# A change to a kernel

A Trainium2 kernel in raw Bass. Each change is traced through the code before it is run; then its result is given, and at the end why.

## The inputs

The reference program's inputs, by name, type and shape:

~~~text
L0_attn_hidden_states: float32 [4, 1024, 128]
L0_attn_Wq: float32 [128, 128]
L0_attn_bq: float32 [128]
L0_attn_Wk: float32 [8, 128]
L0_attn_Wv: float32 [8, 128]
L0_attn_bv: float32 [8]
L0_attn_Wo: float32 [128, 128]
L0_attn_bo: float32 [128]
L0_ffn_w_gate: int32 [384, 128]
L0_ffn_w_up: int32 [384, 128]
L0_ffn_w_down: int32 [128, 384]
L1_attn_Wq: float32 [128, 128]
L1_attn_bq: float32 [128]
L1_attn_Wk: float32 [128, 128]
L1_attn_bk: float32 [128]
L1_attn_Wv: float32 [128, 128]
L1_attn_bv: float32 [128]
L1_attn_Wo: float32 [128, 128]
L1_attn_bo: float32 [128]
L1_attn_beta: float32 [1]
L1_ffn_w_gate: int32 [384, 128]
L1_ffn_w_up: int32 [384, 128]
L1_ffn_w_down: int32 [128, 384]
~~~

## The kernel

This version passes the check below. Parts that the changes do not touch are left out, as marked.

~~~python
import numpy as np
import concourse.bass as bass
from concourse import mybir
from contextlib import ExitStack
F32 = mybir.dt.float32
BF16 = mybir.dt.bfloat16
I32 = mybir.dt.int32
ACT = mybir.ActivationFunctionType
ALU = mybir.AluOpType
AX = mybir.AxisListType
ds = bass.ds
B, T, D = 4, 1024, 128
P = 128
H0, HD = 16, 8
HID = 384
BLK = HID // P
NT = B * T // P
TPC = 4
CH = TPC * P
NC = B * T // CH
# ... lines 21 to 24 left out
HPG = H0 // HG
PAIRS = B * HG
UNITS = 2 * PAIRS
KT = T // P
GROUPS = KT * 2
A_STEPS = TPC * HPG
PROWS = 6 * HD
UP = 64
MROWS = 2
ARENA = 44 * CH
W_Q0, W_KV0, W_O0, W_Q1, W_K1, W_V1, W_O1 = range(7)
W_GATE, W_UP, W_DOWN = (7, 16), (10, 19), (13, 22)
NW = 25
def build(nc, x_in, wf_in, wi_in, vec_in, bo_in, out):
    ctx = ExitStack()
    with ctx:
        def sb(name, shape, dt=F32):
            return ctx.enter_context(nc.sbuf_tensor(name, shape, dt))
        def sem(name):
            return ctx.enter_context(nc.semaphore(name))
        q_near = nc.dram_tensor("q_near", [HD, 2, UNITS, HPG, CH], BF16, kind="Internal").ap()
        q_far = nc.dram_tensor("q_far", [HD, 2, UNITS, HPG, CH], BF16, kind="Internal").ap()
        k_near = nc.dram_tensor("k_near", [PAIRS, HD, 2, 2 * T], BF16, kind="Internal").ap()
        k_far = nc.dram_tensor("k_far", [PAIRS, HD, 2 * T], BF16, kind="Internal").ap()
        c_scr = nc.dram_tensor("c_scr", [PAIRS, 2, P, CH], F32, kind="Internal").ap()
        r_scr = nc.dram_tensor("r_scr", [PAIRS, 2, 4, 2, CH], F32, kind="Internal").ap()
        n_scr = nc.dram_tensor("n_scr", [PAIRS, P // HG, T], F32, kind="Internal").ap()
# ... lines 52 to 56 left out
        xres = sb("xres", [P, NT, D])
        xnT = sb("xnT", [P, B * T])
        wT = sb("wT", [P, NW, D])
# ... lines 60 to 63 left out
        ones_row = sb("ones_row", [MROWS, T], BF16)
        bo_b = sb("bo_b", [P, 2, D])
        cols = sb("cols", [P, 24])
        bq0c, kvbc, bq1c, bk1c, bv1c = (cols[:, n:n + 1] for n in range(5))
        bq1s, bk1s, be = (cols[:, n:n + 1] for n in range(5, 8))
# ... lines 69 to 76 left out
        probs = sb("probs", [P, 2, 4, CH])
        xn = probs[:, :, :, :].rearrange("p a b n -> p (a b n)").rearrange("p (n d) -> p n d", d=D)
        v_st = sb("v_st", [P, 2, KT, 2, 32])
        qa = sb("qa", [P, 2, HPG, CH], BF16)
        ka = sb("ka", [P, 2, T], BF16)
        qb = sb("qb", [P, 2, HPG, CH], BF16)
        kb = sb("kb", [P, 2, T], BF16)
        negmax = sb("negmax", [P, 2, 2, HPG, TPC])
        w_diff = sb("w_diff", [P, 2, D // 2])
        nm_turned = sb("nm_turned", [P, 2, 2, HPG * TPC])
        nm_parts = sb("nm_parts", [P, 2, 2, MROWS, HPG * TPC], BF16)
        ctx_raw = sb("ctx_raw", [P, 2, CH])
# ... lines 89 to 91 left out
        def carve(buffer, at):
            at = [at]
            def part(words):
                at[0] += words
                assert at[0] <= buffer.shape[-1], (at, buffer.shape)
                return buffer[:, at[0] - words:at[0]]
# ... lines 98 to 100 left out
        qf = part(NC * CH).rearrange("p (c t) -> p c t", c=NC)
        nat_words = part(NW * D)
        int_words = part(18 * D)
        w_int = int_words.bitcast(I32).rearrange("p (n d) -> p n d", d=D)
        kvT, k_rest = part(T), part(T)
        k_parts = part(3 * T // 2).bitcast(BF16).rearrange("p (n t) -> p n t", n=3)
        q_rest = part(2 * CH).rearrange("p (s t) -> p s t", s=2)
        q_parts = part(3 * CH).bitcast(BF16).rearrange("p (s n t) -> p s n t", s=2, n=3)
        kvT0 = qf[0:32, 2:4, :].rearrange("p c t -> p (c t)")
        k_parts0 = qf[0:32, 4:7, :].rearrange("p c t -> p (c t)").bitcast(BF16).rearrange("p (n t) -> p n t", n=3)
        k_rest0 = ctx_raw[0:32, :, :].rearrange("p u t -> p (u t)")
        y_sb = part(2 * CH).rearrange("p (s t) -> p s t", s=2)
        hid0 = nat_words[:, 0:2 * BLK * CH].rearrange("p (s n t) -> p s n t", s=2, n=BLK)
        silu0 = int_words[:, 0:2 * CH].rearrange("p (s t) -> p s t", s=2)
        up0 = part(2 * CH).rearrange("p (s t) -> p s t", s=2)
        spare = carve(xnT, 2 * T)
        ctx_in, rec_in = (spare(T)[0:P // HG].rearrange("p (u t) -> p u t", u=2) for _ in range(2))
        part = carve(arena, 0)
        def two(n=1):
            return part(2 * n * CH).rearrange("p (s n t) -> p s n t", s=2, n=n)[:, :, 0 if n == 1 else slice(0, n), :]
        hid1 = two(BLK)
        silu1, up1 = probs[:, 0, :, :], probs[:, 1, :, :]
# ... lines 123 to 130 stand in the diff
        def xnT1(b, n):
            at = b % 2 * T + n * CH
            return xnT[:, at:at + CH]
        ps = ctx.enter_context(nc.psum_tensor("ps", [P, 8, CH], F32))
        ident_ready = sem("ident_ready")
        consts_ready = sem("consts_ready")
        x_loaded = [sem(f"x_loaded{n}") for n in range(NC)]
        wf_loaded = [sem(f"wf_loaded{n}") for n in range(2)]
        wi_loaded = [sem(f"wi_loaded{n}") for n in range(2)]
        vec_loaded = sem("vec_loaded")
        bo_loaded = sem("bo_loaded")
        kb_ones = sem("kb_ones")
# ... lines 143 to 171 left out
        max_taken = sem("max_taken")
# ... lines 173 to 175 left out
        b_scores = sem("b_scores")
        exp_done = sem("exp_done")
        pv_done = sem("pv_done")
        ctx_taken = sem("ctx_taken")
        ctx_stored = [sem(f"ctx_stored{n}") for n in range(2)]
        sums_in = sem("sums_in")
        rsum_ready = sem("rsum_ready")
        rsum_stored = sem("rsum_stored")
        ctx_loaded = sem("ctx_loaded")
        ctx_n_ready = sem("ctx_n_ready")
        ctx_n_stored = sem("ctx_n_stored")
        gu_done = [sem(f"gu_done{n}") for n in range(2)]
        gu_taken = [sem(f"gu_taken{n}") for n in range(2)]
        h_ready = [sem(f"h_ready{n}") for n in range(2)]
        y_done = [sem(f"y_done{n}") for n in range(2)]
        y_taken = sem("y_taken")
        x_added = [sem(f"x_added{n}") for n in range(2)]
        cn_loaded = sem("cn_loaded")
        proj_done = sem("proj_done")
        proj_added = sem("proj_added")
        ln_step = sem("ln_step")
        xn1_ready = sem("xn1_ready")
        x1_turned = sem("x1_turned")
        xnT1_ready = sem("xnT1_ready")
        x1_biased = sem("x1_biased")
        qk1_done = sem("qk1_done")
        v1_done = sem("v1_done")
        sig_ready = sem("sig_ready")
        kv_ready = sem("kv_ready")
        scans = sem("scans")
        ones_ready = sem("ones_ready")
        pair_ready = sem("pair_ready")
        den_step = sem("den_step")
# ... lines 209 to 214 left out
        def wait(eng, s, count):
            if not isinstance(count, int) or count > 0:
                eng.wait_ge(s, count)
# ... lines 218 to 227 left out
        def order_a():
# ... lines 229 to 233 left out
            for n in range(UNITS * GROUPS):
                steps.append([None, None])
                for half in range(2):
                    u, at = divmod(n, GROUPS)
                    if u and (at, half) == (1, 0):
                        lo, hi = slots[a % 2]
                        old = ctx_bank[-1]
                        if abs(old - hi) == 1 and a < ALL_A:
                            ctx_bank.append(lo)
                            slots[a % 2], moved[u] = sorted((old, hi)), a
                        elif abs(old - lo) == 1 and a < ALL_A:
# ... lines 245 to 248 left out
                    elif a < ALL_A:
# ... lines 250 to 252 left out
            assert a == ALL_A and ctx_bank[-1] == LAST_CTX, ctx_bank
# ... lines 254 to 260 left out
            tt, h = divmod(s, HPG // 2)
            return HPG // 2 * part + h, tt
        def parts(b, tc):
            if (b, tc) == (B - 1, 1):
                return slice(0, TPC // 2), slice(TPC // 2, TPC)
            return (slice(0, TPC),)
        def is_first(b):
            return isinstance(b, int) and b == 0
        def y_bank(part):
            return ONES_BANK if part == slice(0, TPC // 2) else Y_BANK
        def is_last(b):
            return isinstance(b, int) and b == B - 1
# ... lines 273 to 285 stand in the diff
            src, parts = nm_turned[:, par, part, :], nm_parts[:, par, part, :, :]
            eng.wait_ge(negmax_turned, j + 1)
            wait(eng, m_in[par][part], 16 * M_LOADS * (u // 2))
            ops.tensor_copy(parts[:, 0, :], src).then_inc(nm_step, 1)
            eng.wait_ge(nm_step, MROWS * j + 1)
            ops.tensor_tensor(parts[:, 1, :], src, parts[:, 0, :], ALU.subtract).then_inc(nm_step, 1)
        def split_q(eng, c, step):
            s = c % 2
            parts = q_parts[:, s, :, :]
            if step == 0:
                eng.wait_ge(q_f32, c + 1)
                for g in range(HG):
                    wait(eng, q_stored[s][g], 64 * (c // 2))
            wait(eng, q_step, 4 * c + step)
            if step in (0, 2):
                dst, src = parts[:, step // 2, :], (qf[:, c, :], q_rest[:, s, :])[step // 2]
                copy = nc.scalar.copy if c >= SPLIT_FROM else nc.vector.tensor_copy
                copy(dst, src).then_inc(q_step, 1)
            else:
                dst, src, part = ((q_rest[:, s, :], qf[:, c, :], parts[:, 0, :]),
                                  (parts[:, 2, :], q_rest[:, s, :], parts[:, 1, :]))[step // 2]
                subtract = nc.gpsimd.tensor_tensor if c >= SPLIT_FROM else nc.vector.tensor_tensor
                subtract(dst, src, part, ALU.subtract).then_inc(q_step, 1)
        def split_k(eng, n, step):
            src, parts, rest = ((kvT0, k_parts0, k_rest0), (kvT, k_parts, k_rest))[n]
# ... lines 311 to 313 left out
            if step in (0, 2):
                copy = (nc.vector.tensor_copy, nc.scalar.copy)[n]
                copy(parts[:, 1 + step // 2, :], (src, rest)[step // 2][:, :]).then_inc(k_split[n], 1)
            else:
                dst, a, b = ((rest[:, :], src[:, :], parts[:, 1, :]),
# ... lines 319 to 321 left out
        def store_q(eng, c, g):
            b, tc = divmod(c, 2)
            rows = slice(HPG * HD * g, HPG * HD * (g + 1))
            eng.wait_ge(q_step, 4 * c + 4)
            u = 2 * (HG * b + g) + tc
            for scr, j, m in ((q_near, 0, 0), (q_near, 1, 1), (q_far, 0, 0), (q_far, 1, 2)):
                dst = scr[:, j, u, :, :].rearrange("d h t -> h d t")
                eng.dma_start(dst, q_parts[rows, tc, m, :]).then_inc(q_stored[tc][g], 16)
        @block.sync
        def _(sp):
            for c in range(NC):
                sp.dma_start(xres[:, c * TPC:(c + 1) * TPC, :],
                             x_in.rearrange("b t d -> (b t) d")[c * CH:(c + 1) * CH, :]
                             .rearrange("(n p) d -> p n d", p=P)).then_inc(x_loaded[c], 16)
            def store_k(b, g, stored):
                rows = k_parts[32 * b:32 * b + HD, :, :] if b else k_parts0[0:HD, :, :]
                near = rows[:, 1:3, :].rearrange("p n t -> p (n t)").unsqueeze(1).broadcast_to([HD, 2, 2 * T])
                sp.dma_start(k_near[HG * b + g, :, :, :], near).then_inc(stored, 16)
                sp.dma_start(k_far[HG * b + g, :, :], rows[:, 0:2, :].rearrange("p n t -> p (n t)")).then_inc(stored, 16)
            def stacks(q_dst, k_dst, low, i, par):
                qn = qn_rd[:, ds(2 * i + par, 1), :].broadcast_to([2 * HD, 2, HPG * CH])
# ... lines 343 to 350 left out
            def load_a(i, par):
                u = 2 * i + par
                moves = stacks(qa, ka, UP, i, par)
                wait(sp, a_scores, A_STEPS * (u - 1))
                for dst, src in moves:
                    sp.dma_start(dst, src).then_inc(a_in[par], 16)
            def load_b(i, par):
                u = 2 * i + par
                moves = stacks(qb, kb, 0, i, par)
                wait(sp, pv_done, GROUPS * (u - 1))
                for dst, src in moves:
                    sp.dma_start(dst, src).then_inc(b_in[par], 16)
# ... lines 363 to 366 left out
            def load_m(i, par, part):
                j = 2 * (2 * i + par) + part
                sp.wait_ge(nm_step, MROWS * (j + 1))
                for p in range(MROWS):
                    for blk in range(MBLK):
                        dst = qb[PROWS + p:PROWS + p + 1, par, :, :].rearrange("p h (n b c) -> p (h n) b c", b=MBLK, c=32)
                        at = 32 * blk
                        sp.dma_start(dst[:, HALF_A * part:HALF_A * (part + 1), blk, :],
                                     nm_parts[at:at + HALF_A, par, part, p, :]).then_inc(m_in[par][part], 16)
# ... lines 376 to 380 left out
            def load_sums(p):
                src = c_scr[ds(p, 1), :, :, :]
                src = bass.AP(tensor=c_scr.tensor, offset=src.offset + 16 * CH,
                              ap=[[32 * CH, 8], [64, 16], [1, 64]])
                address(sp, src)
                for n in range(2):
                    sp.wait_ge(ctx_stored[n], 16 * (p + 1))
                sp.dma_start(sums[:, :], src).then_inc(sums_in, 16)
# ... lines 389 to 393 left out
            def load_ctx(p):
                moves = []
                for par in range(2):
                    for s in range(2):
                        rows = slice(32 * s, 32 * s + 32)
                        moves.append((ctx_in[rows, par, :], c_rd[ds(p, 1), par, :, 8 * s:8 * s + 8, :].squeeze(0)))
                        moves.append((rec_in[rows, par, :], r_scr[ds(p, 1), par, :, s, :].squeeze(0).unsqueeze(1)
                                      .broadcast_to([4, HD, CH])))
                address(sp, *(src for _, src in moves))
                sp.wait_ge(rsum_stored, 16 * (p + 1))
                wait(sp, ctx_n_stored, 16 * p)
                for dst, src in moves:
                    sp.dma_start(dst, src).then_inc(ctx_loaded, 16)
# ... lines 407 to 412 left out
            for par in range(2):
                sp.dma_start(kb[PROWS:PROWS + MROWS, par, :], ones_row[:, :]).then_inc(kb_ones, 16)
# ... lines 415 to 442 left out
                load_m(0, 0, c - 4)
            sp.wait_ge(q_stored[0][1], 64)
            load_a(1, 0)
            for c in range(STORED_FIRST, NC):
                for g in range(HG):
                    store_q(sp, c, g)
            sp.wait_ge(k_stored[1], 32 * (B - 1) * HG)
            for tc in range(2):
                for g in range(HG):
                    sp.wait_ge(q_stored[tc][g], 64 * B)
            def load_cn(b):
                src = n_scr[ds(2 * b, 2)].rearrange("i r t -> (i r) t")
# ... lines 455 to 462 stand in the diff
                if not is_first(i):
                    store_ctx(i - 1, 1)
                    load_b(i, 1)
                    load_v(i, 1)
                    load_m(i, 0, 1)
                    load_sums(i - 1)
                load_m(i, 1, 0)
                if not is_first(i):
                    store_rsum(i - 1)
                    load_ctx(i - 1)
                if not last:
                    load_a(i + 1, 1)
                if last:
                    load_cn(0)
                store_ctx(i, 0)
                if not last:
# ... lines 479 to 483 left out
                if not last:
# ... lines 485 to 488 left out
            def store(b, tc):
                dst = out[ds(b, 1), tc * CH:(tc + 1) * CH, :].squeeze(0).rearrange("(n p) d -> p n d", p=P)
# ... lines 491 to 507 left out
        def add_y0(pool, c):
            pool.wait_ge(y_taken, c + 1)
            pool.wait_ge((xn_ready, xn_late)[c // XN_LATE], TPC * (c % XN_LATE + 1))
            tiles = xres[:, TPC * c:TPC * (c + 1), :]
            nc.gpsimd.tensor_tensor(tiles, tiles, y_sb[:, c % 2, :].rearrange("p (n d) -> p n d", d=D),
                                    ALU.add).then_inc(x_added[0], 1)
        @block.gpsimd
        def _(pool):
# ... lines 516 to 555 left out
            def bias_x(c):
                pool.wait_ge(bo_loaded, 16)
                pool.wait_ge(x_added[0], c + 1)
                tiles = xres[:, TPC * c:TPC * (c + 1), :]
                nc.gpsimd.tensor_tensor(tiles, tiles, bo_b[:, 0, :].unsqueeze(1).broadcast_to([P, TPC, D]),
# ... lines 561 to 593 left out
            def bias_x1(b):
                pool.wait_ge(proj_added, 2 * b + 2)
                for n in range(2):
                    nc.gpsimd.tensor_tensor(xres[:, ds(bt * b + TPC * n, TPC), :], x1[:, TPC * n:TPC * n + TPC, :],
                                            bo_b[:, 1, :].unsqueeze(1).broadcast_to([P, TPC, D]),
# ... lines 599 to 623 left out
        def _(act):
            act.dma_start(wT[:, 0:W_O0, :], wf_in[:, 0:W_O0, :]).then_inc(wf_loaded[0], 16)
# ... lines 626 to 628 left out
            def silu_and_up(layer, n, at, act_g, up):
                slot = n % GU_SLOTS[layer]
                wait(act, h_ready[layer], n + 1 - GU_SLOTS[layer])
                for r in range(2):
                    act.wait_ge(gu_done[layer], 2 * n + r + 1)
                    src = ps[:, gu_bank(layer, 2 * at + r), :]
                    if r == 0:
                        nc.scalar.activation(act_g[:, slot, :], src, ACT.Silu).then_inc(gu_taken[layer], 1)
                    else:
                        nc.scalar.copy(up[:, slot, :], src).then_inc(gu_taken[layer], 1)
            def take_xnT0(c):
                act.wait_ge(x_turned, c + 1)
                nc.scalar.copy(xnT[:, c * CH:(c + 1) * CH], ps[:, 2 + c % 2, :]).then_inc(xnT_ready, 1)
# ... lines 642 to 645 left out
            def take_kv(n):
                for h in range(2):
                    act.wait_ge(kv_proj[n], h + 1)
                    rows, dst = ((slice(0, 32), kvT0), (slice(0, P), kvT))[n]
                    nc.scalar.activation(dst[:, h * CH:(h + 1) * CH], ps[rows, h, :], ACT.Identity,
                                         bias=kvbc[rows, :]).then_inc(kvT_ready[n], 1)
            def take_q(c):
                act.wait_ge(q_proj, c + 1)
                nc.scalar.activation(qf[:, c, :], ps[:, q_bank(c), :], ACT.Identity, bias=bq0c,
                                     scale=Q_SCALE).then_inc(q_f32, 1)
            def take_y0(c):
                act.wait_ge(y_done[0], c + 1)
                wait(act, x_added[0], c - 1)
                nc.scalar.copy(y_sb[:, c % 2, :], ps[:, CTX_BANK, :]).then_inc(y_taken, 1)
# ... lines 660 to 668 left out
            act.dma_start(wT[:, W_O0:7, :], wf_in[:, W_O0:7, :]).then_inc(wf_loaded[1], 16)
# ... lines 670 to 700 left out
            nc.scalar.activation(be, be, ACT.Exp).then_inc(be_exp, 1)
            def normalise1(b):
                act.wait_ge(ln_step, LN_STEPS * (b + 1))
                wait(act, x1_turned, 2 * b)
                for t in range(bt):
                    nc.scalar.activation(xn1[:, t, :], x1[:, t, :], ACT.Identity, bias=nmr[:, t:t + 1],
                                         scale=rstd[:, t:t + 1]).then_inc(xn1_ready, 1)
            def take_xnT1(b):
                for n in range(2):
                    act.wait_ge(x1_turned, 2 * b + n + 1)
                    nc.scalar.copy(xnT1(b, n), ps[:, turn_bank(b, n), :]).then_inc(xnT1_ready, 1)
            def load_table(func):
                nc.scalar.activation(table[:, :], table[:, :], func)
            def take_ctx(i, par):
                u = 2 * i + par
                act.wait_ge(pv_done, GROUPS * (u + 1))
                wait(act, ctx_stored[par], 16 * i)
                nc.scalar.copy(ctx_raw[:, par, :], ps[:, ctx_bank[u], :]).then_inc(ctx_taken, 1)
            def exps(i):
                for g in range(2 * GROUPS):
                    n = 2 * GROUPS * i + g
                    wait(act, pv_done, n - 1)
                    if is_first(i) and g == 1:
                        take_y0(NC - 1)
# ... lines 725 to 735 stand in the diff
            take_ctx(PAIRS - 1, 1)
            def heads(b, tc):
                c = 2 * b + tc
                act.wait_ge(qk1_done, 2 * c + 1)
                wait(act, num_step, 3 * (c - 1))
                src = ps[:, QK_BANKS[2 * tc], :]
                nc.scalar.activation(s_q[:, tc, :], src, ACT.Sigmoid, bias=q_bias, scale=be).then_inc(sig_ready, 1)
                nc.scalar.activation(s_qn[:, tc, :], src, ACT.Sigmoid, bias=nq_bias, scale=nbe).then_inc(sig_ready, 1)
                act.wait_ge(qk1_done, 2 * c + 2)
                wait(act, scans, 3 * (c - 1))
                src = ps[:, QK_BANKS[2 * tc + 1], :]
                nc.scalar.activation(s_k[:, tc, :], src, ACT.Sigmoid, bias=k_bias, scale=be).then_inc(sig_ready, 1)
                nc.scalar.activation(s_kn[:, tc, :], src, ACT.Sigmoid, bias=nk_bias, scale=nbe).then_inc(sig_ready, 1)
            def mix(b):
# ... lines 750 to 756 left out
                for at in range(2 * BLK):
                    silu_and_up(1, 2 * BLK * b + at, at, silu1, up1)
                    if at == BLK - 1 and not is_first(b) and not is_last(b):
# ... lines 760 to 764 left out
        def _(dve):
            nc.vector.memset(table[:, :], 0.0)
            nc.vector.memset(negmax[:, :, :, :, :], 0.0).then_inc(negmax_zero, 1)
            def inverse_root(r, v, t, s, n):
                nc.vector.tensor_scalar(r.bitcast(I32), v.bitcast(I32), -0.5, ROOT_GUESS, ALU.mult, ALU.add
                                        ).then_inc(s, 1)
                for k in range(NEWTON):
                    at = n + 3 * k
                    dve.wait_ge(s, at + 1)
                    nc.vector.tensor_tensor(t, r, r, ALU.mult).then_inc(s, 1)
                    dve.wait_ge(s, at + 2)
                    nc.vector.scalar_tensor_tensor(out=t, in0=t, scalar=-0.5, in1=v, op0=ALU.mult,
                                                   op1=ALU.mult).then_inc(s, 1)
                    dve.wait_ge(s, at + 3)
# ... lines 779 to 793 left out
            def deviations0(n):
                lo, hi = LN_GROUPS[n]
                at = 2 * (hi - lo) + 1
                dve.wait_ge(stats_step[n], at)
                inverse_root(rstd[:, lo:hi], vare[:, lo:hi], tmp32[:, lo:hi], stats_step[n], at)
# ... lines 799 to 802 left out
            def cast_weights(n):
                dve.wait_ge(wi_loaded[n], 16)
                nc.vector.tensor_scalar(wT[:, 7 + 9 * n:16 + 9 * n, :], w_int[:, 9 * n:9 * n + 9, :], W_SCALE, None,
                                        ALU.mult).then_inc(w_cast, 1)
            def subtract_pairs():
                dve.wait_ge(wf_loaded[1], 16)
                for n, s in enumerate((W_Q1, W_K1)):
                    v = wT[:, s, :].rearrange("p (h e) -> p h e", e=2)
# ... lines 811 to 835 left out
            for h in range(2):
                dve.wait_ge(v_turned, h + 1)
                src = ps[:, 5 + h, :].rearrange("p (k b c) -> p b k c", b=B, c=32)[:, :, :, HD:2 * HD]
                for s in range(2):
                    for g in range(HG):
                        nc.vector.tensor_copy(v_all[:, g:PAIRS:HG, 4 * h:4 * h + 4, s, HD * s:HD * s + HD],
                                              src).then_inc(v_all_ready, 1)
            def max_step(a):
# ... lines 844 to 848 left out
                nc.vector.tensor_reduce(negmax[:, par, h // (HPG // 2), h % (HPG // 2), tt:tt + 1], ps[:, lo:hi + 1, :], AX.XY,
                                        ALU.max, negate=True).then_inc(max_taken, 1)
            def turn_max(j):
                u, part = divmod(j, 2)
                par = u % 2
                dve.wait_ge(max_taken, HALF_A * (j + 1))
# ... lines 855 to 871 left out
            def maxima(i):
                for g in range(2 * GROUPS):
                    for a in a_steps(2 * GROUPS * i + g):
# ... lines 875 to 877 left out
                        elif a == ALL_A - 1:
# ... lines 879 to 886 left out
            nc.vector.tensor_tensor(dk_b, bk1c, bk1s, ALU.subtract).then_inc(be_step, 1)
            dve.wait_ge(be_step, 2)
            nc.vector.tensor_tensor(q_bias, dq_b, be, ALU.mult).then_inc(be_step, 1)
            nc.vector.tensor_tensor(k_bias, dk_b, be, ALU.mult).then_inc(be_step, 1)
            nc.vector.tensor_scalar(nbe, be, -1.0, None, ALU.mult).then_inc(be_step, 1)
            dve.wait_ge(be_step, 4)
            nc.vector.tensor_scalar(nq_bias, q_bias, -1.0, None, ALU.mult).then_inc(be_step, 1)
            nc.vector.tensor_scalar(nk_bias, k_bias, -1.0, None, ALU.mult).then_inc(be_step, 1)
            def add_proj(b, n):
                if n == 0:
                    wait(dve, xn1_ready, bt * b)
                    wait(dve, x1_biased, 2 * b)
# ... lines 899 to 905 stand in the diff
                for t in range(TPC * n, TPC * n + TPC):
                    nc.vector.bn_stats(stats1[:, t, :], x1[:, t, :]).then_inc(bn_step, 1)
            def statistics(b):
                dve.wait_ge(bn_step, bt * (b + 1))
                for t in range(bt):
                    nc.vector.bn_aggr(mv1[:, t, :], stats1[:, t, :]).then_inc(ln_step, 1)
                dve.wait_ge(ln_step, LN_STEPS * b + bt)
                nc.vector.tensor_scalar(vare[:, 0:bt], mv1[:, :, 1], EPS, None, ALU.add).then_inc(ln_step, 1)
            def normalise(b):
                dve.wait_ge(ln_step, LN_STEPS * b + bt + 1)
                inverse_root(rstd[:, 0:bt], vare[:, 0:bt], tmp32[:, 0:bt], ln_step, LN_STEPS * b + bt + 1)
                nc.vector.scalar_tensor_tensor(out=nmr[:, 0:bt], in0=mv1[:, :, 0], scalar=-1.0, in1=rstd[:, 0:bt],
                                               op0=ALU.mult, op1=ALU.mult).then_inc(ln_step, 1)
            def first_input(b):
                for t in range(bt):
                    nc.vector.tensor_scalar(xn1[:, t, :], x1[:, t, :], mv1[:, t, 0:1], rstd[:, t:t + 1],
                                            ALU.subtract, ALU.mult).then_inc(xn1_ready, 1)
            def first_copies():
                for n in range(2):
                    dve.wait_ge(x1_turned, n + 1)
                    nc.vector.tensor_copy(xnT1(0, n), ps[:, turn_bank(0, n), :]).then_inc(xnT1_ready, 1)
            def products(b, tc):
# ... lines 928 to 930 left out
                for dst, k in ((kv, s_k), (kvn, s_kn)):
                    nc.vector.scalar_tensor_tensor(out=dst[:, tc, :], in0=ps[:, 2, :], scalar=bv1c,
                                                   in1=k[:, tc, :], op0=ALU.add, op1=ALU.mult
                                                   ).then_inc(kv_ready, 1)
            def running_sums(b, tc):
                c = 2 * b + tc
                dve.wait_ge(kv_ready, 2 * c + 2)
# ... lines 938 to 940 left out
                for n, (dst, k) in enumerate(((c_k, s_k), (c_kv, kv), (c_kvn, kvn))):
                    start = 0.0 if tc == 0 else dst[:, 0, CH - 1:CH]
                    nc.vector.tensor_tensor_scan(dst[:, tc, :], ps[:, ONES_BANK, :], k[:, tc, :], start,
                                                 ALU.mult, ALU.add).then_inc(scans, 1)
            def invert(b, tc):
                c = 2 * b + tc
                dve.wait_ge(den_done, c + 1)
                nc.vector.reciprocal(p4[:, tc, :], ps[:, DEN_BANK, :]).then_inc(rden_ready, 1)
# ... lines 949 to 954 left out
            def add_y1(tc, b):
                wait(dve, out_stored[tc], 16 * b)
                dve.wait_ge(x1_biased, 2 * b + 2)
                for part in parts(b, tc):
                    at = bt * b + TPC * tc
                    dve.wait_ge(y_done[1], 2 * b + tc + 1 + part.start // 2)
                    nc.vector.tensor_tensor(result[:, tc, part, :], xres[:, at + part.start:at + part.stop, :],
                                            ps[:, y_bank(part), :].rearrange("p (n d) -> p n d", d=D)[:, part, :],
                                            ALU.add).then_inc(x_added[1], 1)
            for n in range(2):
                add_proj(0, n)
                tile_sums(0, n)
# ... lines 967 to 977 stand in the diff
            dve.wait_ge(exp_done, 4 * UNITS * GROUPS)
            nc.vector.memset(ps[:, ONES_BANK, :], 1.0).then_inc(ones_ready, 1)
            dve.wait_ge(ones_ready, 1)
            def mix(b):
                if is_last(b):
                    add_y1(0, b - 1)
                products(b, 0)
                running_sums(b, 0)
                if is_first(b):
                    invert_sums(PAIRS - 1)
                else:
                    add_y1(1, b - 1)
# ... lines 990 to 1008 left out
        def _(pe):
            def turn(dst, src):
                return nc.tensor.transpose(dst, src, ident[:, :])
            pe.wait_ge(ident_ready, 2)
            for n in range(WARM_UP):
                nc.tensor.matmul(ps[:, CTX_BANK, 0:P], ident[:, :], ident[:, :], start=True, stop=True)
            def gate_or_up(layer, n, at, rhs):
                k, r = at // 2 % BLK, at % 2
                wait(pe, gu_taken[layer], n + 1 - GU_BANKS[layer])
                nc.tensor.matmul(ps[:, gu_bank(layer, at), :], wT[:, (W_GATE, W_UP)[r][layer] + k, :], rhs,
                                 start=True, stop=True).then_inc(gu_done[layer], 1)
            def gates0(c):
                for n in range(2 * BLK * c, 2 * BLK * (c + 1)):
                    gate_or_up(0, n, n % (4 * BLK), xnT[:, c * CH:(c + 1) * CH])
            def down0(c, t):
# ... lines 1024 to 1026 left out
                for k in range(BLK):
                    last = nc.tensor.matmul(ps[:, CTX_BANK, t * D:(t + 1) * D], hid0[:, c % 2, k, t * P:(t + 1) * P],
                                            wT[:, W_DOWN[0] + k, :], start=(k == 0), stop=(k == BLK - 1))
                if t == TPC - 1:
                    last.then_inc(y_done[0], 1)
            def project_kv(n):
                for h in range(2):
                    for b in range((1, B)[n]):
                        last = nc.tensor.matmul(ps[32 * b:32 * b + 32, h, :], wT[:, W_KV0, 0:32],
                                                xnT[:, b * T + h * CH:b * T + (h + 1) * CH], start=True, stop=True)
                    last.then_inc(kv_proj[n], 1)
            def project_q(c):
                nc.tensor.matmul(ps[:, q_bank(c), :], wT[:, W_Q0, :], xnT[:, c * CH:(c + 1) * CH],
                                 start=True, stop=True).then_inc(q_proj, 1)
            def turn_v():
                pe.wait_ge(kvT_ready[1], 2)
                pe.wait_ge(gu_taken[0], 2 * BLK * SPLIT_FROM)
                for h in range(2):
                    for n in range(4):
                        k = 4 * h + n
                        last = turn(ps[:, 5 + h, n * P:(n + 1) * P], kvT[:, k * P:(k + 1) * P])
                    last.then_inc(v_turned, 1)
            def piece0(m):
                c, r = divmod(m + 2 * BLK, 2 * BLK + TPC)
                c += SPLIT_FROM
                if r < 2 * BLK:
                    n = 2 * BLK * c + r
                    gate_or_up(0, n, n % (4 * BLK), xnT[:, c * CH:(c + 1) * CH])
                else:
                    down0(c - 1, r - 2 * BLK)
            def turn_xn0(c):
                pe.wait_ge((xn_ready, xn_late)[c // XN_LATE], TPC * (c % XN_LATE + 1))
                wait(pe, xnT_ready, c - 1)
                for n in range(TPC):
                    last = turn(ps[:, 2 + c % 2, n * P:(n + 1) * P], xn[:, TPC * c + n, :])
                last.then_inc(x_turned, 1)
            for c in range(EARLY):
                turn_xn0(c)
            pe.wait_ge(wf_loaded[0], 16)
# ... lines 1066 to 1078 left out
            gates0(EARLY)
            for c in range(2 * EARLY, NC):
                turn_xn0(c)
            pe.wait_ge(xnT_ready, NC)
            pe.wait_ge(kvT_ready[0], 2)
            project_kv(1)
            for t in range(TPC):
                down0(1, t)
            turn_v()
            for c in range(EARLY, NC):
                if c in (3, 4):
                    pe.wait_ge(v_all_ready, 4 * (c - 2))
                wait(pe, q_f32, c - 2 if c > 4 else 0)
# ... lines 1092 to 1119 stand in the diff
                h, tt = head_and_tile(s)
                rows = slice(UP, UP + PROWS)
                if half == 0:
                    if s == 0:
                        pe.wait_ge(a_in[par], A_LOADS * (loads + 1))
                    wait(pe, max_taken, a - 1)
                    if a in old_ctx:
                        pe.wait_ge(ctx_taken, old_ctx[a])
                if a < START_A and half == 1:
                    if s == 0:
                        pe.wait_ge(b_in[par], B_LOADS)
                    rows, q, k = slice(0, PROWS), qb, kb
                else:
                    q, k = qa, ka
                mm = nc.tensor.matmul(ps[:, a_banks[a][half], :], q[rows, par, h, tt * P:(tt + 1) * P],
                                      k[rows, par, half * CH:(half + 1) * CH], start=True, stop=True)
                if half == 1:
                    mm.then_inc(a_scores, 1)
            def a_step(a):
                for half in range(2):
                    a_half(a, half)
            def b_score(i, g, k):
                n = 2 * GROUPS * i + g
                par, u_g = divmod(g, GROUPS)
                slot, kt = divmod(u_g, KT)
                rows = slice(0, PROWS + MROWS)
                if u_g == 0 and k == 0:
                    pe.wait_ge(b_in[par], B_LOADS * (i + 1))
                    pe.wait_ge(v_in[par], 16 * (i + 1))
# ... lines 1149 to 1157 stand in the diff
                n = 2 * GROUPS * i + g
                par, u_g = divmod(g, GROUPS)
                slot, kt = divmod(u_g, KT)
                cols = slice(half * CH // 2, (half + 1) * CH // 2)
                pe.wait_ge(exp_done, 4 * n + 4)
                u = 2 * i + par
                if u_g == 0 and u in moved:
                    pe.wait_ge(max_taken, moved[u] - 1)
                elif u_g == 0:
                    wait(pe, ctx_taken, u)
                for q in range(4):
                    last = nc.tensor.matmul(ps[32 * q:32 * q + 32, ctx_bank[u], cols], v_st[:, par, kt, slot, :],
                                            probs[:, g % 2, q, cols], start=(u_g == 0 and half == 0),
                                            stop=(u_g == GROUPS - 1 and half == 1), skip_group_check=True)
                if half == 1:
                    last.then_inc(pv_done, 1)
# ... lines 1174 to 1182 left out
            def main(i):
                for g in range(2 * GROUPS):
                    steps = a_order[2 * GROUPS * i + g]
                    for k in range(2):
                        b_score(i, g, k)
                        if steps[0] is not None:
                            a_half(steps[0], k)
                    before = (i, g - 1) if g > 0 else None if is_first(i) else (i - 1, 2 * GROUPS - 1)
                    if before:
                        if is_first(i) and g == 1:
                            pe.wait_ge(y_taken, NC)
                        pv(*before, 0)
# ... lines 1195 to 1200 stand in the diff
                            a_half(steps[1], k)
                    if before:
                        pv(*before, 1)
# ... lines 1204 to 1216 stand in the diff
            def query(b, tc):
                if tc == 0:
                    pe.wait_ge(xnT1_ready, 2 * b + 2)
                    wait(pe, sig_ready, 8 * b)
                else:
                    wait(pe, gu_taken[1], 4 * BLK * b)
                nc.tensor.matmul(ps[:, QK_BANKS[2 * tc], :], wT[:, W_Q1, :], xnT1(b, tc), start=True, stop=True
                                 ).then_inc(qk1_done, 1)
            def key(b, tc):
                if tc == 0:
                    wait(pe, gu_taken[1], 4 * BLK * b)
                else:
                    pe.wait_ge(sig_ready, 8 * b + 2)
                nc.tensor.matmul(ps[:, QK_BANKS[2 * tc + 1], :], wT[:, W_K1, :], xnT1(b, tc), start=True, stop=True
                                 ).then_inc(qk1_done, 1)
            def value(b, tc):
                wait(pe, kv_ready, 2 * (2 * b + tc))
                nc.tensor.matmul(ps[:, 2, :], wT[:, W_V1, :], xnT1(b, tc), start=True, stop=True).then_inc(v1_done, 1)
            def pair_sums(b, tc):
# ... lines 1236 to 1238 left out
                nc.tensor.matmul(ps[:, DEN_BANK, :], pair[:, :], p3[:, tc, :], start=True, stop=True
                                 ).then_inc(den_done, 1)
            def gates_and_ups(b, tc, blocks=range(2 * BLK)):
                for r in blocks:
                    at = 2 * BLK * tc + r
                    gate_or_up(1, 4 * BLK * b + at, at, xnT1(b, tc))
            def project(b, tc):
# ... lines 1246 to 1249 left out
                for part in parts(b, tc):
                    tiles = range(part.start, part.stop)
                    bank = y_bank(part)
                    if bank == ONES_BANK:
# ... lines 1254 to 1256 left out
                    for n in tiles:
                        for k in range(BLK):
                            nc.tensor.matmul(ps[:, bank, n * D:(n + 1) * D], hid1[:, tc, k, n * P:(n + 1) * P],
                                             wT[:, W_DOWN[1] + k, :], start=(n == part.start and k == 0), stop=False,
                                             skip_group_check=True)
                pe.wait_ge(attn_ready, c + 1)
                for part in parts(b, tc):
                    tiles = range(part.start, part.stop)
                    bank = y_bank(part)
                    for n in tiles:
                        last = nc.tensor.matmul(ps[:, bank, n * D:(n + 1) * D], attn[:, tc, n * P:(n + 1) * P],
                                                wT[:, W_O1, :], start=False, stop=(n == part.stop - 1), skip_group_check=True)
                    last.then_inc(y_done[1], 1)
# ... lines 1270 to 1272 left out
            def mix(b):
# ... lines 1274 to 1278 left out
                if is_first(b):
                    for n in range(2):
                        turn_xn1(1, n)
# ... lines 1282 to 1286 left out
                if is_first(b):
                    pe.wait_ge(xnT1_ready, 4)
                pair_sums(b, 0)
                gates_and_ups(b, 0, range(2, 2 * BLK))
                if not is_first(b) and not is_last(b):
                    for n in range(2):
                        turn_xn1(b + 1, n)
                gates_and_ups(b, 1, range(TPC))
                if b + 2 < B:
                    project_ctx(b + 2, 0)
                pair_sums(b, 1)
                gates_and_ups(b, 1, range(TPC, 2 * BLK))
                if b + 2 < B:
                    project_ctx(b + 2, 1)
                project(b, 0)
            batches(mix)
            project(B - 1, 1)
A_LOADS, B_LOADS = 16 * 4, 16 * 4
MBLK = P // 32
M_LOADS = MROWS * MBLK
HALF_A = A_STEPS // 2
START_A = A_STEPS + 12
ALL_A = UNITS * A_STEPS
CTX_BANK, LAST_CTX = 4, 0
EARLY = 2
SPLIT_FROM = 3
XN_LATE, WARM_UP = 6, 28
# ... lines 1314 to 1320 stand in the diff
GU_BANKS, GU_SLOTS = (3, 2), (2, 4)
DEN_BANK, ONES_BANK, Y_BANK = 1, 7, LAST_CTX
QK_BANKS = (4, 5, 6, 4)
_INS = ['L0_attn_hidden_states', 'weights', 'int_weights', 'vectors', 'output_biases']
def _layout(np, i):
    pairs = [np.ascontiguousarray(i[f"L0_attn_W{n}"]).T for n in "qkv"]
    kv0 = np.concatenate([pairs[1], pairs[2], np.zeros((D, D - 2 * HD), np.float32)], axis=1)
    weights = np.stack([pairs[0], kv0, i['L0_attn_Wo'].T, i['L1_attn_Wq'].T, i['L1_attn_Wk'].T, i['L1_attn_Wv'].T,
                        i['L1_attn_Wo'].T], axis=1)
    ints = []
    for n in range(2):
        ints += [i[f"L{n}_ffn_w_gate"].T, i[f"L{n}_ffn_w_up"].T,
                 i[f"L{n}_ffn_w_down"].T.reshape(BLK, P, D).transpose(1, 0, 2).reshape(P, BLK * D)]
    int_weights = np.concatenate(ints, axis=1).reshape(P, 6 * BLK, D)
# ... lines 1335 to 1344 left out
def kernel(**inputs):
# ... lines 1346 to 1356 left out
    args.append(nc.dram_tensor("out_0_dram", (B, T, D), F32, kind="ExternalOutput").ap())
# ... lines 1358 to 1360 left out
~~~

## The check

Each version is built for the chip and then run in the instruction-level simulator with its race detector on. The run must end, and the outputs must be finite and agree with the reference within bounds. A version can fail by a data race, a semaphore race, a deadlock, NaN or inf, wrong values, a read of memory that it has not written, or a refusal by the build. The simulator fills memory that was never written with NaN and refuses most reads of bytes that still belong to an earlier tile.

## Change 1, to the kernel above

~~~diff
--- before.py
+++ after.py
@@ -123,8 +123,9 @@
         (s_q, s_qn, s_k, s_kn, kv, kvn, c_kv, c_kvn, c_k, c_kn, p1, p2, p3, p4, attn) = (
             two() for _ in range(15))
         result = two().rearrange("p s (n d) -> p s n d", d=D)
-        cn = qa[:].rearrange("p s h t -> p (s h t)").bitcast(F32)[:, 0:T]
-        xn1 = qa[:].rearrange("p s h t -> p (s h t)").bitcast(F32)[:, T:2 * T].rearrange("p (n d) -> p n d", d=D)
+        qa_words = qa[:].rearrange("p s h t -> p (s h t)").bitcast(F32)
+        cn = [qa_words[:, T * n:T * n + T] for n in range(2)]
+        xn1 = qa_words[:, 2 * T:3 * T].rearrange("p (n d) -> p n d", d=D)
         x1 = part(T).rearrange("p (n d) -> p n d", d=D)
         bt = 2 * TPC
         stats1, mv1 = stats[:, 0:bt, :], mv[:, 0:bt, :]
@@ -273,13 +274,17 @@
         def is_last_pair(i):
             return isinstance(i, int) and i == PAIRS - 1
         def turn_bank(b, n):
-            return 3 if n == 0 else DEN_BANK if b == 1 else 2
+            return ((2, 1), (3, DEN_BANK), (3, 2), (3, 2))[b][n]
+        def proj_bank(b, n):
+            return ((3, 2), (1, 3), (3, 3), (3, 3))[b][n]
+        def in_drain(i, g):
+            return is_last_pair(i) and g >= DRAIN_AT
         def gu_bank(layer, at):
             return 5 + at % GU_BANKS[layer]
         def q_bank(c):
             return 5 + c % 3 if c >= EARLY else (4, 3)[c]
-        def b_bank(g, k):
-            return 5 + (4 * g + k) % 3
+        def b_bank(i, g, k):
+            return DRAIN_BANK + k if in_drain(i, g) else 5 + (4 * g + k) % 3
         def split_max(eng, ops, j):
             u, part = divmod(j, 2)
             par = u % 2
@@ -455,8 +460,8 @@
                 if b == 0:
                     sp.wait_ge(a_scores, A_STEPS * UNITS)
                 sp.wait_ge(ctx_n_stored, 16 * min(2 * b + 2, PAIRS))
-                wait(sp, proj_done, 2 * b)
-                sp.dma_start(cn, src).then_inc(cn_loaded, 16)
+                wait(sp, proj_done, 2 * (b - 1))
+                sp.dma_start(cn[b % 2], src).then_inc(cn_loaded, 16)
             def during(i):
                 last = isinstance(i, int) and i + 1 >= PAIRS
                 last2 = isinstance(i, int) and i + 2 >= PAIRS
@@ -725,11 +730,18 @@
                     u, u_g = divmod(n, GROUPS)
                     if u_g == 1 and u in moved:
                         take_ctx(*divmod(u - 1, 2))
+                    if in_drain(i, g):
+                        for k in (0, 2):
+                            bank = b_bank(i, g, k)
+                            act.wait_ge(b_scores, 4 * n + k + 2)
+                            nc.scalar.activation(probs[:, g % 2, k:k + 2, :], ps[:, bank:bank + 2, :],
+                                                 ACT.Exp).then_inc(exp_done, 2)
+                        continue
                     for k in range(4):
                         if u and (u_g, k) == (0, 3) and u not in moved:
                             take_ctx(*divmod(u - 1, 2))
                         act.wait_ge(b_scores, 4 * n + k + 1)
-                        nc.scalar.activation(probs[:, g % 2, k, :], ps[:, b_bank(g, k), :],
+                        nc.scalar.activation(probs[:, g % 2, k, :], ps[:, b_bank(i, g, k), :],
                                              ACT.Exp).then_inc(exp_done, 1)
             pairs(exps)
             load_table(ACT.Sigmoid)
@@ -899,7 +911,7 @@
                 dve.wait_ge(x_biased, 2 * b + n + 1)
                 dve.wait_ge(proj_done, 2 * b + n + 1)
                 nc.vector.tensor_tensor(x1[:, TPC * n:TPC * n + TPC, :], xres[:, ds(bt * b + TPC * n, TPC), :],
-                                        ps[:, 3, :].rearrange("p (n d) -> p n d", d=D),
+                                        ps[:, proj_bank(b, n), :].rearrange("p (n d) -> p n d", d=D),
                                         ALU.add).then_inc(proj_added, 1)
             def tile_sums(b, n):
                 dve.wait_ge(proj_added, 2 * b + n + 1)
@@ -967,11 +979,11 @@
             statistics(0)
             normalise(0)
             first_input(0)
-            first_copies()
             for n in range(2):
                 add_proj(1, n)
                 tile_sums(1, n)
             statistics(1)
+            first_copies()
             normalise(1)
             dve.wait_ge(x1_turned, 2)
             first_input(1)
@@ -1092,28 +1104,43 @@
                 project_q(c)
             pe.wait_ge(q_f32, NC)
             gates0(SPLIT_FROM)
-            def project_ctx(b, n):
-                pe.wait_ge(wf_loaded[1], 16)
-                if n == 0:
-                    pe.wait_ge(cn_loaded, 16 * (b + 1))
-                    pe.wait_ge(max_taken, ALL_A)
-                    wait(pe, xnT1_ready, 2 * b)
-                else:
-                    pe.wait_ge(proj_added, 2 * b + 1)
-                for t in range(TPC):
-                    last = nc.tensor.matmul(ps[:, 3, t * D:(t + 1) * D],
-                                            cn[:, n * CH + t * P:n * CH + (t + 1) * P], wT[:, W_O0, :],
+            def project_ctx(b, n, tiles=range(TPC)):
+                for t in tiles:
+                    if t == 0:
+                        pe.wait_ge(wf_loaded[1], 16)
+                        pe.wait_ge(cn_loaded, 16 * (b + 1))
+                        pe.wait_ge(max_taken, ALL_A)
+                        if (b, n) == (1, 1):
+                            pe.wait_ge(proj_added, 1)
+                        elif b > 1:
+                            pe.wait_ge((xnT1_ready, proj_added)[n], 2 * b + n)
+                    last = nc.tensor.matmul(ps[:, proj_bank(b, n), t * D:(t + 1) * D],
+                                            cn[b % 2][:, n * CH + t * P:n * CH + (t + 1) * P], wT[:, W_O0, :],
                                             start=True, stop=True)
-                last.then_inc(proj_done, 1)
-            def turn_xn1(b, n):
-                pe.wait_ge(xn1_ready, bt * b + TPC * (n + 1))
-                if n == 0:
-                    pe.wait_ge(proj_added, 2 * b + 2)
-                elif b != 1:
-                    wait(pe, kv_ready, 4 * b)
-                for t in range(TPC):
+                    if t == TPC - 1:
+                        last.then_inc(proj_done, 1)
+            def turn_xn1(b, n, tiles=range(TPC)):
+                for t in tiles:
+                    if t == 0:
+                        pe.wait_ge(xn1_ready, bt * b + TPC * (n + 1))
+                        if n == 0:
+                            pe.wait_ge(proj_added, 2 * b + 2)
+                        elif b == 0:
+                            pe.wait_ge(proj_added, 3)
+                        elif b > 1:
+                            pe.wait_ge(kv_ready, 4 * b)
                     last = turn(ps[:, turn_bank(b, n), t * P:(t + 1) * P], xn1[:, n * TPC + t, :])
-                last.then_inc(x1_turned, 1)
+                    if t == TPC - 1:
+                        last.then_inc(x1_turned, 1)
+            def drain_piece(q):
+                for m in (2 * q, 2 * q + 1):
+                    if m < 2 * TPC:
+                        project_ctx(0, m // TPC, [m % TPC])
+                if 0 <= q - TPC < 2 * TPC:
+                    project_ctx(1, (q - TPC) // TPC, [(q - TPC) % TPC])
+                for m in (2 * (q - 3 * TPC), 2 * (q - 3 * TPC) + 1):
+                    if 0 <= m < 2 * TPC:
+                        turn_xn1(0, m // TPC, [m % TPC])
             def a_half(a, half):
                 loads, pos = divmod(a, 2 * A_STEPS)
                 par, s = divmod(pos, A_STEPS)
@@ -1149,9 +1176,15 @@
                 if kt == 0 and k == 0:
                     pe.wait_ge(m_in[par][slot], 16 * M_LOADS * (i + 1))
                 j = 4 * g + k
-                if j != 2:
+                if in_drain(i, g):
+                    used = [m for m in range(4) if b_bank(i, g - 1, m) == b_bank(i, g, k)]
+                    if used:
+                        pe.wait_ge(exp_done, 4 * (n - 1) + used[-1] + 1)
+                    else:
+                        pe.wait_ge(max_taken, ALL_A)
+                elif j != 2:
                     wait(pe, exp_done, 4 * n + k - (1 if j < 2 else 2))
-                nc.tensor.matmul(ps[:, b_bank(g, k), :], kb[rows, par, kt * P:(kt + 1) * P],
+                nc.tensor.matmul(ps[:, b_bank(i, g, k), :], kb[rows, par, kt * P:(kt + 1) * P],
                                  qb[rows, par, 4 * slot + k, :], start=True, stop=True
                                  ).then_inc(b_scores, 1)
             def pv(i, g, half):
@@ -1195,6 +1228,8 @@
                     else:
                         for t in range(2):
                             down0(NC - 1, t)
+                    if in_drain(i, g):
+                        drain_piece(2 * (g - DRAIN_AT))
                     for k in range(2):
                         b_score(i, g, 2 + k)
                         if steps[1] is not None:
@@ -1204,13 +1239,8 @@
                     else:
                         for t in range(2, TPC):
                             down0(NC - 1, t)
-                    for b in range(2):
-                        at = PROJECT_AT[b]
-                        if is_last_pair(i) and g in (at, at + 1):
-                            project_ctx(b, g - at)
-                    if is_last_pair(i) and g == TURN_AT:
-                        for n in range(2):
-                            turn_xn1(0, n)
+                    if in_drain(i, g):
+                        drain_piece(2 * (g - DRAIN_AT) + 1)
             pairs(main)
             for half in range(2):
                 pv(PAIRS - 1, 2 * GROUPS - 1, half)
@@ -1314,7 +1344,7 @@
 STORED_FIRST = 6
 PIECES = (2 * BLK + TPC) * (NC - SPLIT_FROM) - 2 * BLK
 LN_GROUPS = ((0, 2 * TPC), (2 * TPC, NT))
-PROJECT_AT, TURN_AT = (19, 27), 25
+DRAIN_AT, DRAIN_BANK = 18, 4
 ROOT_GUESS, NEWTON = 1597463007.0, 3
 ROOT_STEPS = 1 + 3 * NEWTON
 LN_STEPS = 2 * TPC + 1 + ROOT_STEPS + 1
~~~

### Trace

1. Hunks in order.
- `cn` becomes a list of two T-word views of `qa`, and `xn1` moves to words 2T..3T.
- `turn_bank`, `proj_bank` and `b_bank` choose new PSUM banks. `in_drain` marks groups g >= 18 of the last pair, where scores use banks 4..7.
- `load_cn` waits `proj_done` 2(b-1) and writes `cn[b % 2]`.
- `exps` takes two banks per ACTIVATE in the drain and increments `exp_done` by 2.
- `add_proj` reads `proj_bank`. `first_copies` moves behind `statistics(1)`.
- `project_ctx` and `turn_xn1` take tile lists, and `drain_piece` deals them out. `b_score` gets drain waits.
- `main` calls two pieces per drain group. `DRAIN_AT, DRAIN_BANK = 18, 4`.

2. Space and shape. `4*slot+k` with two slots indexes the heads, so HPG is 8 (HG 2, PAIRS 8, UNITS 16). `qa` holds 2*8*512 = 8192 bf16, or 4096 words = 4T. `cn[0]` is 0..T, `cn[1]` is T..2T, `xn1` is 2T..3T; they are disjoint and inside. Old `qa` contents are last read by the A matmuls. `load_cn(0)` waits `a_scores, A_STEPS * UNITS`, and `load_cn(1)` follows on the same issuing engine. `xn1` is written only after `proj_done`, behind `max_taken, ALL_A`. The reuse of `qa` closes.

3. Score banks at the entry to the drain. For g = 17, `5 + (68 + k) % 3` gives 7, 5, 6, 7. At g = 18:
- k=0 takes bank 4, has no previous user and waits `max_taken, ALL_A`.
- k=1 takes bank 5 and waits 4(n-1)+2.
- k=2 takes bank 6 and waits 4(n-1)+3.
- k=3 takes bank 7 with used [0, 3], so it waits 4(n-1)+4.

At g = 19 each k waits for its own k, and the increments of 2 make 4(n-1)+1 pass at +2, after the pair is read. Could unit 14's context still sit in bank 4? If it moved, a later A step takes the old bank behind `ctx_taken, old_ctx[a]`, and `max_taken, ALL_A` covers that step. If it did not move, the bank is `LAST_CTX` = 0. No conflict here.

4. ACT in the drain. For k in (0, 2) it waits `b_scores` 4n+2 and 4n+4, reads ps banks 4:6 and 6:8, and writes `probs[:, g % 2, k:k+2, :]`; both sides are [P, 2, CH]. `pv_done, n - 1` still protects `probs`. The context reads fall at g = 16 or 17, so `continue` skips none. The total is still 4 per group, so `exp_done, 4 * UNITS * GROUPS` is reached before the ones memset.

5. Pieces. There are 14 groups, so q = 0..27. q 0..3 project batch 0 (two tiles each), q 4..11 project batch 1, and q 12..15 transpose batch 0. Each tile occurs once, and t == 3 increments.

6. Projection and turn banks.
- (0,0) takes bank 3 and (0,1) bank 2, both free once `max_taken` is ALL_A.
- (1,0) takes bank 1. (1,1) takes bank 3 again, behind `proj_added, 1`, which is DVE's read of (0,0).
- Turn (0,0) takes bank 2 behind `proj_added` 2; turn (0,1) takes bank 1 behind `proj_added` 3.
- Turn (1,0) takes bank 3 behind `proj_added` 4.
- Project (2,0) takes bank 3 behind `xnT1_ready` 4, and (2,1) behind `proj_added` 5.

These reuses are ordered. Turn (1,1) takes bank 1, last read by `first_copies`; `query(0, 0)` waits `xnT1_ready` 2, though its place in `mix` is left out.

7. Does moving `first_copies` make a cycle? DVE runs `add_proj(0)`, `first_input(0)`, `add_proj(1)`, `statistics(1)`, then waits `x1_turned`. PE's turn (0,1) needs `proj_added` 3, which DVE reaches before `first_copies`. `first_input(1)` still waits `x1_turned, 2`. No cycle appears in these lines.

8. The double-buffered `cn`. Every `load_cn` increments one semaphore: `sp.dma_start(cn[b % 2], src).then_inc(cn_loaded, 16)`. Formerly the load for b = 1 waited `proj_done` 2, which PE increments only after passing `cn_loaded, 16`, so just one load was ever in flight. Now `wait(sp, proj_done, 2 * (b - 1))` for b = 1 is a count of 0, and `wait` then emits nothing. What else could hold load 1 back until PE has passed `cn_loaded >= 16`?

9. `load_cn(1)` also waits `ctx_n_stored, 64`, which concerns the first four pairs only. In `during`, `load_cn(0)` is followed by `store_ctx(i, 0)`. That store concerns unit 14, whose `take_ctx` runs at g = 16 or 17, while PE's first `cn_loaded` wait comes in the middle of g = 18. So that store proves nothing about load 0. The call of `load_cn(1)` is in left-out lines. It cannot follow the store of the last unit's context, because PE needs load 1 at q = 4 (g = 20), before the final `pv`. No printed line between the two loads waits on anything that PE or DVE does after the batch 0 wait.

10. Does the shared issuing queue order the two loads? The Trainium skill's page on DMA says that it does not. A transfer is spread over up to 16 engines that finish independently, completion is not FIFO per issuing engine, and two DMAs in flight on one semaphore can let a wait pass early; it asks for one semaphore per in-flight slot. Here `pe.wait_ge(cn_loaded, 16 * (b + 1))` with b = 0 wants 16. Load 1's increments can supply some of those 16 while `cn[0]` is still landing, and PE may then read `cn[0]` unfinished.

11. Loads 2 and 1, briefly. Load 2 waits `proj_done` 2, which PE raises at q = 3, before its `cn_loaded, 32` wait at q = 4. The same overlap is possible there unless a left-out line puts load 2 behind the last context store. The buffer itself is safe: `cn[0]` is rewritten only after `proj_done` 2.

12. Other liveness. `load_cn(0)` waits on early counts and is issued before unit 14's store. Load 1 is now needed at g = 20 instead of 27. The printed SP lines before it need nothing past g = 17, so no hang is shown.

13. Weighing. Banks, counts, views and engine order hold in the printed lines. What remains is `cn_loaded`: two buffers, one semaphore, and the one wait that kept the loads apart gone for b = 1. The forecast is a semaphore race at PE's wait for 16, reported even if the loads happen to finish in order. The possible stale read of `cn[0]` follows from that same wait. Uncertainty lies in the unseen place of `load_cn(1)` and in how strictly the detector treats one queue.

Verdict before the run: it fails with a semaphore race (chance of passing: 27 in 100).

### Result

The version failed with a semaphore race.

~~~text
SemaphoreRace: SP (I-794) increments semaphore 187:cn_loaded from 16 to 32 and is not ordered after PE (I-12135)'s wait for it >= 16, which can be met by SP (I-779) (incremented it to 16) and also by this update: on hardware the wait may pass after either.
~~~

## Trying a fix

Steps 8 to 10 found this. I-779 and I-794 are SP's loads of batches 0 and 1 into `cn`, which raise `cn_loaded` to 16 and 32. I-12135 is PE's wait for 16 in `project_ctx`. A repair can give each half of `cn` its own count, so both loads may stay in flight.

~~~diff
--- before.py
+++ after.py
@@ -192,5 +192,5 @@
         y_taken = sem("y_taken")
         x_added = [sem(f"x_added{n}") for n in range(2)]
-        cn_loaded = sem("cn_loaded")
+        cn_loaded = [sem(f"cn_loaded{n}") for n in range(2)]
         proj_done = sem("proj_done")
         proj_added = sem("proj_added")
@@ -462,5 +462,5 @@
                 sp.wait_ge(ctx_n_stored, 16 * min(2 * b + 2, PAIRS))
                 wait(sp, proj_done, 2 * (b - 1))
-                sp.dma_start(cn[b % 2], src).then_inc(cn_loaded, 16)
+                sp.dma_start(cn[b % 2], src).then_inc(cn_loaded[b % 2], 16)
             def during(i):
                 last = isinstance(i, int) and i + 1 >= PAIRS
@@ -1109,5 +1109,5 @@
                     if t == 0:
                         pe.wait_ge(wf_loaded[1], 16)
-                        pe.wait_ge(cn_loaded, 16 * (b + 1))
+                        pe.wait_ge(cn_loaded[b % 2], 16 * (b // 2 + 1))
                         pe.wait_ge(max_taken, ALL_A)
                         if (b, n) == (1, 1):
~~~

Batches 0 and 2 raise one semaphore to 16 and 32, batches 1 and 3 the other. Load 2 waits for `proj_done` 2 and load 3 for 4, and PE raises these only after both its waits on the earlier load of that half. So no uncounted increment is open. One more semaphore is small. The risks are a left-out use of `cn_loaded`, the unseen place of `load_cn(1)`, and a second fault in the new bank order that this race hid. A pass is likely. Chance of passing: 77 in 100.

The patched version passed the check.

The run confirms that one count per half of `cn` removes the race, and it shows neither a further fault nor a hang. It was not run on a chip. The patch cures the fault and gives up none of the change: loads 0 and 1 may still overlap. The same split covers load 2 against PE's wait for batch 1, so no other printed place needs mending.

## Why change 1 failed

The deciding rule is in the message: load 1's increment is not ordered after PE's wait for 16, which it can also meet; the Trainium skill's DMA page advises one semaphore per in-flight slot. Before the change, load 1 waited for `proj_done` 2, which PE raises only after passing its wait for load 0.

A chip could be harmed: the same page says early completions of a later DMA can fill the count, so PE might read `cn[0]` before it has landed.

The trace in hindsight. Steps 8 to 10 decided it, and the message confirms them.

Step 12 has a false phrase: `load_cn(0)` "waits on early counts". Its `ctx_n_stored` count is 32, but it also waits for `a_scores, A_STEPS * UNITS`, which is 32 * 16 = 512, all the A steps. Where the last A step falls is not printed, but PE waits for `max_taken, ALL_A` before the first score of g = 18, so a later A step would hang. The patched version keeps that schedule and passes, so every A step falls by g = 17, and the doubt about a hang in the simulator is settled.

Step 9 could only bound the place of `load_cn(1)`, whose call is in left-out lines; the message bears out that nothing orders it after PE's wait.

To carry over. When a single buffer filled by DMA becomes two and the wait before the next load is relaxed, check whether one semaphore now counts two loads in flight. For each wait, ask how the later load's increment is ordered. An increment that the wait does not count is safe when it comes after the wait, or after all the increments that the wait counts, and it can race when it is ordered after neither.
